# A change to a kernel

A Trainium2 kernel in Tile for eight cores. Each change is traced through the code before it is run; then its result is given, and at the end why.

## The inputs

From the reference program:

~~~python
kernel_name = 'mk_adj_preln_d1_adj_r2_a94aad'
_drawn_inputs = setup_float32
def setup_float32(seed: int=0):
    np.random.seed(seed)
    _w = jnp.asarray
    def _rec_inputs():
        import jax
        import jax.numpy as jnp
        _gk = jax.random.key(0)
        x = 7.22e-05 + 1 * jax.random.normal(jax.random.fold_in(_gk, 1), (8, 1024, 512), jnp.float32)
        _a = jax.random.bernoulli(jax.random.fold_in(_gk, 2), 0.015625, (8, 1024, 1024))
        _a = jnp.logical_or(_a, jnp.swapaxes(_a, -1, -2))
        _a = jnp.logical_or(_a, jnp.eye(1024, dtype=bool))
        _af = _a.astype(jnp.float32)
        _af = _af * jax.random.uniform(jax.random.fold_in(_gk, 3), (8, 1024, 1024), jnp.float32, 0.05, 4.42607)
        adj = _af
        return (x, adj)
    x, adj = _rec_inputs()
    def _L0_gnn_setup():
        import jax, jax.numpy as jnp
        import numpy as np
        NUM_HEADS = 16
        key = jax.random.key(0)
        ks = jax.random.split(key, 7)
        B, N, D = (16, 256, 512)
        return {'x': jax.random.normal(ks[0], (B, N, D), dtype=jnp.float32), 'spatial_encoding': jax.random.normal(ks[1], (B, N, N), dtype=jnp.float32), 'edge_encoding': jax.random.normal(ks[2], (B, N, N), dtype=jnp.float32), 'Wq': jax.random.normal(ks[3], (D, D), dtype=jnp.float32) * D ** (-0.5), 'Wk': jax.random.normal(ks[4], (D, D), dtype=jnp.float32) * D ** (-0.5), 'Wv': jax.random.normal(ks[5], (D, D), dtype=jnp.float32) * D ** (-0.5), 'Wo': jax.random.normal(ks[6], (D, D), dtype=jnp.float32) * D ** (-0.5)}
    _L0_gnn_all = _L0_gnn_setup()
    _L0_gnn_in = {k: v for k, v in _L0_gnn_all.items() if k in ('Wq', 'Wk', 'Wv', 'Wo')}
    del _L0_gnn_all
    return {'x': x, 'adj': adj, 'L0_gnn_Wq': _L0_gnn_in['Wq'], 'L0_gnn_Wk': _L0_gnn_in['Wk'], 'L0_gnn_Wv': _L0_gnn_in['Wv'], 'L0_gnn_Wo': _L0_gnn_in['Wo']}
def setup_float32(seed=0):
    import zlib
    import numpy as np
    out = dict(_drawn_inputs(seed))
    spreads = {}
    factors = {'L0_gnn_Wq': 3.331, 'L0_gnn_Wk': 3.282}
    for name, (base, spread) in spreads.items():
        noise = np.random.default_rng([zlib.crc32(name.encode()), seed]).standard_normal(out[name].shape)
        drawn = base * np.exp(spread * noise) if base else spread * noise
        out[name] = jnp.asarray(drawn.astype(out[name].dtype))
    for name, factor in factors.items():
        out[name] = (out[name] * factor).astype(out[name].dtype)
    return out
def setup_inputs():
    return {k: jnp.asarray(v).astype(jnp.bfloat16) for k, v in setup_float32(0).items()}
~~~

## The kernel

This version passes the check below.

~~~python
from concourse import mybir
import concourse.bass as bass
import concourse.masks as masks
BF = mybir.dt.bfloat16
F32 = mybir.dt.float32
ACTF = mybir.ActivationFunctionType
ALU = mybir.AluOpType
AX = mybir.AxisListType
N, D, H, HD = 1024, 512, 16, 32
NT = N // 128
KT = D // 128
HG = 4
NC2 = 512
SCALE = D ** -0.5
EPS = 1e-5
def input_shard_spec():
    ax = ("core_a", "core_b", "hbm")
    return {"x": (ax, None, None), "adj": (ax, None, None)}
def kernel(tc, ins, outs):
    nc = tc.nc
    x, adj = ins["x"], ins["adj"]
    out = outs[0]
    with (
        tc.sbuf_pool(name="const", bufs=1) as cp,
        tc.sbuf_pool(name="work", bufs=2) as wp,
        tc.sbuf_pool(name="pp", bufs=10) as pp,
        tc.psum_pool(name="ps_s", bufs=2) as ps_s,
        tc.psum_pool(name="ps_a", bufs=1) as ps_a,
        tc.psum_pool(name="ps_m", bufs=2) as ps_m,
    ):
        setup = tc.sbuf_pool(name="setup", bufs=1)
        sp = setup.__enter__()
        ident = cp.tile([128, 128], BF, name="ident")
        masks.make_identity(nc, ident[:])
        ones = cp.tile([128, 32], BF, name="ones")
        nc.vector.memset(ones[:], 1.0)
        xs = cp.tile([128, NT, D], BF, name="xs")
        xr = x[0].rearrange("(t p) d -> p t d", p=128)
        for i in range(4):
            nc.sync.dma_start(out=xs[:, 2 * i:2 * i + 2, :], in_=xr[:, 2 * i:2 * i + 2, :])
        wraw = {}
        for nm in ("Wq", "Wk", "Wv", "Wo"):
            w = sp.tile([128, KT, D], BF, name="raw" + nm)
            wr = ins["L0_gnn_" + nm][:, :].rearrange("(t p) d -> p t d", p=128)
            nc.scalar.dma_start(out=w[:], in_=wr)
            wraw[nm] = w
        adjs = sp.tile([128, NT, N], BF, name="adjs")
        ar = adj[0].rearrange("(t p) m -> p t m", p=128)
        for i in range(4):
            nc.sync.dma_start(out=adjs[:, 2 * i:2 * i + 2, :], in_=ar[:, 2 * i:2 * i + 2, :])
        st = cp.tile([128, NT, 6], F32, name="st")
        mv = cp.tile([128, NT, 2], F32, name="mv")
        for t in range(NT):
            nc.vector.bn_stats(st[:, t, :], xs[:, t, :])
            nc.vector.bn_aggr(mv[:, t, :], st[:, t, :])
        ve = cp.tile([128, NT], F32, name="ve")
        nc.vector.tensor_scalar(ve[:], mv[:, :, 1], EPS, None, op0=ALU.add)
        sd = cp.tile([128, NT], F32, name="sd")
        nc.scalar.activation(sd[:], ve[:], ACTF.Sqrt)
        rs = cp.tile([128, NT], F32, name="rs")
        nc.vector.reciprocal(rs[:], sd[:])
        hT = cp.tile([128, KT, N], BF, name="hT")
        hn = sp.tile([128, NT, D], BF, name="hn")
        for t in range(NT):
            nc.vector.tensor_scalar(hn[:, t, :], xs[:, t, :], mv[:, t, 0:1], rs[:, t:t + 1],
                                    op0=ALU.subtract, op1=ALU.mult)
        wT = {}
        def trans_w(nm):
            wt = cp.tile([128, KT, D], BF, name="T" + nm)
            for kt in range(KT):
                p = ps_m.tile([128, 512], BF, name="misc")
                for ot in range(KT):
                    nc.tensor.transpose(p[:, ot * 128:(ot + 1) * 128],
                                        wraw[nm][:, ot, kt * 128:(kt + 1) * 128], ident[:])
                nc.scalar.copy(wt[:, kt, :], p[:])
            wT[nm] = wt
        trans_w("Wq")
        trans_w("Wk")
        for kt in range(KT):
            for hf in range(2):
                p = ps_m.tile([128, 512], BF, name="misc")
                for j in range(4):
                    t = hf * 4 + j
                    nc.tensor.transpose(p[:, j * 128:(j + 1) * 128],
                                        hn[:, t, kt * 128:(kt + 1) * 128], ident[:])
                nc.vector.tensor_scalar(hT[:, kt, hf * 512:(hf + 1) * 512], p[:], 0.0, None, op0=ALU.max)
        qT = [cp.tile([128, N], BF, name=f"qT{g}") for g in range(HG)]
        kT = [cp.tile([128, N], BF, name=f"kT{g}") for g in range(HG)]
        V = [cp.tile([128, D], BF, name=f"V{t}") for t in range(NT)]
        def proj_qk(dst, nm, g, hf):
            p = ps_m.tile([128, 512], F32, name="misc")
            for kt in range(KT):
                nc.tensor.matmul(p[:], wT[nm][:, kt, g * 128:(g + 1) * 128],
                                 hT[:, kt, hf * 512:(hf + 1) * 512], start=kt == 0, stop=kt == KT - 1)
            nc.vector.tensor_copy(dst[g][:, hf * 512:(hf + 1) * 512], p[:])
        def proj_v(t):
            p = ps_m.tile([128, 512], F32, name="misc")
            for kt in range(KT):
                nc.tensor.matmul(p[:], hT[:, kt, t * 128:(t + 1) * 128], wT["Wv"][:, kt, :],
                                 start=kt == 0, stop=kt == KT - 1)
            nc.vector.tensor_copy(V[t][:], p[:])
        ET = [cp.tile([128, N], BF, name=f"ET{t}") for t in range(NT)]
        def make_E(mt):
            p = ps_m.tile([128, N], BF, name="misc")
            for t in range(NT):
                nc.tensor.transpose(p[:, t * 128:(t + 1) * 128], adjs[:, t, mt * 128:(mt + 1) * 128], ident[:])
            nc.scalar.activation(ET[mt][:], p[:], ACTF.Exp, scale=2.0)
        for hf in range(2):
            proj_qk(kT, "Wk", 0, hf)
            proj_qk(qT, "Wq", 0, hf)
        trans_w("Wv")
        for t in range(NT):
            make_E(t)
            proj_v(t)
        y = cp.tile([128, NT, D], BF, name="y")
        for c in range(N // NC2):
            oT = []
            for g in range(HG):
                if c == 0 and g + 1 < HG:
                    for hf in range(2):
                        proj_qk(kT, "Wk", g + 1, hf)
                        proj_qk(qT, "Wq", g + 1, hf)
                if c == 0 and g == 0:
                    trans_w("Wo")
                po = ps_a.tile([128, NC2], F32, name="po")
                pd = ps_a.tile([128, NC2], F32, name="pd")
                for mt in range(NT):
                    for hp in range(2):
                        ps = ps_s.tile([128, 2, NC2], F32, name="s")
                        for j in range(2):
                            h = hp * 2 + j
                            nc.tensor.matmul(ps[:, j, :], kT[g][h * 32:(h + 1) * 32, mt * 128:(mt + 1) * 128],
                                             qT[g][h * 32:(h + 1) * 32, c * NC2:(c + 1) * NC2],
                                             start=True, stop=True)
                        P = pp.tile([128, 2, NC2], BF, name="P")
                        nc.scalar.activation(P[:], ps[:], ACTF.Exp, scale=SCALE)
                        eb = ET[mt][:, c * NC2:(c + 1) * NC2].unsqueeze(1).to_broadcast([128, 2, NC2])
                        P2 = P
                        eng = nc.gpsimd if (mt % 3 == 2 and hp == 1) else nc.vector
                        eng.tensor_tensor(P2[:], P[:], eb, op=ALU.mult)
                        for j in range(2):
                            h = hp * 2 + j
                            nc.tensor.matmul(po[h * 32:(h + 1) * 32, :],
                                             V[mt][:, (g * 4 + h) * 32:(g * 4 + h + 1) * 32],
                                             P2[:, j, :], start=mt == 0, stop=mt == NT - 1)
                        for j in range(2):
                            h = hp * 2 + j
                            nc.tensor.matmul(pd[h * 32:(h + 1) * 32, :], ones[:], P2[:, j, :],
                                             start=mt == 0, stop=mt == NT - 1)
                rec = wp.tile([128, NC2], F32, name="rec")
                nc.vector.reciprocal(rec[:], pd[:])
                o = wp.tile([128, NC2], BF, name=f"o{g}")
                nc.vector.tensor_tensor(o[:], po[:], rec[:], op=ALU.mult)
                oT.append(o)
            for s in range(NC2 // 128):
                t = c * (NC2 // 128) + s
                p = ps_m.tile([128, 512], F32, name="misc")
                for g in range(HG):
                    nc.tensor.matmul(p[:], oT[g][:, s * 128:(s + 1) * 128], wT["Wo"][:, g, :],
                                     start=g == 0, stop=g == HG - 1)
                nc.vector.tensor_tensor(y[:, t, :], p[:], xs[:, t, :], op=ALU.add)
        setup.__exit__(None, None, None)
        gat = tc.sbuf_pool(name="gat", bufs=1, reuse_waits="tile")
        gp = gat.__enter__()
        every = gp.tile([128, 8, NT, D], BF, name="every")
        with tc.collective(replica_groups=[list(range(8))], shared_outs=[every[:]], sems=1) as cc:
            (recv,) = cc.sems
            inc = cc.remote_dma_broadcast_einops(every[:], y[:], remote_sem=recv, repeat="R p t d -> S p R t d")
            cc.wait_inc(recv, inc, acquire=[every[:]])
        for r in range(8):
            nc.sync.dma_start(out=out[r].rearrange("(t p) d -> p t d", p=128), in_=every[:, r])
        gat.__exit__(None, None, None)
~~~

## The check

Each version is built for the chip and then run in the instruction-level simulator with its race detector on. The run must end, and the outputs must be finite and agree with the reference within bounds. A version can fail by a data race, a semaphore race, a deadlock, NaN or inf, wrong values, a read of memory that it has not written, or a refusal by the build. The simulator fills memory that was never written with NaN and refuses most reads of bytes that still belong to an earlier tile. Tile gives a tile its slot at its first write; tiles of one tag take their slots in the order in which the code first writes them, while other ready work may be reordered; a deadlock over slots is found when the kernel is built. The race detector takes semaphore waits and drains, with what follows from them, as order. Queue order serves between TensorE's matmuls and transposes, except in the row-tile case below; on another engine it does not order a compute instruction's write after an earlier compute instruction's read, whatever the distance. It also counts as data races, when nothing orders them, two engines on one PSUM bank and 32-partition quadrant, reads included; two matmuls from different row tiles of one tiling mode into one bank and quadrant; and two Pool instructions in which different Q7 cores both read or both write the same 16 partitions, the cores being counted from each operand's start partition. A wait on an engine's compute instruction covers its earlier compute instructions. Most reads of SBUF or PSUM bytes last written under another tensor's name are refused, padding included.

## Change 1, to the kernel above

~~~diff
--- before.py
+++ after.py
@@ -5,14 +5,16 @@
 F32 = mybir.dt.float32
 ACTF = mybir.ActivationFunctionType
 ALU = mybir.AluOpType
-AX = mybir.AxisListType
+ET_ = mybir.EngineType
 N, D, H, HD = 1024, 512, 16, 32
 NT = N // 128
 KT = D // 128
 HG = 4
-NC2 = 512
+CH = 256
+NCH = N // CH
 SCALE = D ** -0.5
 EPS = 1e-5
+LAG = 4
 def input_shard_spec():
     ax = ("core_a", "core_b", "hbm")
     return {"x": (ax, None, None), "adj": (ax, None, None)}
@@ -23,142 +25,228 @@
     with (
         tc.sbuf_pool(name="const", bufs=1) as cp,
         tc.sbuf_pool(name="work", bufs=2) as wp,
-        tc.sbuf_pool(name="pp", bufs=10) as pp,
+        tc.sbuf_pool(name="pp", bufs=7) as pp,
         tc.psum_pool(name="ps_s", bufs=2) as ps_s,
         tc.psum_pool(name="ps_a", bufs=1) as ps_a,
-        tc.psum_pool(name="ps_m", bufs=2) as ps_m,
+        tc.psum_pool(name="ps_m", bufs=1) as ps_m,
     ):
         setup = tc.sbuf_pool(name="setup", bufs=1)
         sp = setup.__enter__()
-        ident = cp.tile([128, 128], BF, name="ident")
-        masks.make_identity(nc, ident[:])
-        ones = cp.tile([128, 32], BF, name="ones")
-        nc.vector.memset(ones[:], 1.0)
         xs = cp.tile([128, NT, D], BF, name="xs")
         xr = x[0].rearrange("(t p) d -> p t d", p=128)
         for i in range(4):
             nc.sync.dma_start(out=xs[:, 2 * i:2 * i + 2, :], in_=xr[:, 2 * i:2 * i + 2, :])
         wraw = {}
-        for nm in ("Wq", "Wk", "Wv", "Wo"):
-            w = sp.tile([128, KT, D], BF, name="raw" + nm)
-            wr = ins["L0_gnn_" + nm][:, :].rearrange("(t p) d -> p t d", p=128)
-            nc.scalar.dma_start(out=w[:], in_=wr)
-            wraw[nm] = w
+        for nm in ("Wk", "Wq", "Wv", "Wo"):
+            wraw[nm] = sp.tile([128, KT, D], BF, name="raw" + nm)
+        def load_w(nm, eng):
+            eng.dma_start(out=wraw[nm][:], in_=ins["L0_gnn_" + nm][:, :].rearrange("(t p) d -> p t d", p=128))
+        load_w("Wk", nc.sync)
+        load_w("Wq", nc.sync)
         adjs = sp.tile([128, NT, N], BF, name="adjs")
         ar = adj[0].rearrange("(t p) m -> p t m", p=128)
         for i in range(4):
             nc.sync.dma_start(out=adjs[:, 2 * i:2 * i + 2, :], in_=ar[:, 2 * i:2 * i + 2, :])
-        st = cp.tile([128, NT, 6], F32, name="st")
-        mv = cp.tile([128, NT, 2], F32, name="mv")
+        load_w("Wv", nc.sync)
+        load_w("Wo", nc.sync)
+        ident = cp.tile([128, 128], BF, name="ident")
+        masks.make_identity(nc, ident[:])
+        Vx = [cp.tile([128, H, HD + 1], BF, name=f"V{t}") for t in range(NT)]
         for t in range(NT):
-            nc.vector.bn_stats(st[:, t, :], xs[:, t, :])
-            nc.vector.bn_aggr(mv[:, t, :], st[:, t, :])
-        ve = cp.tile([128, NT], F32, name="ve")
-        nc.vector.tensor_scalar(ve[:], mv[:, :, 1], EPS, None, op0=ALU.add)
-        sd = cp.tile([128, NT], F32, name="sd")
-        nc.scalar.activation(sd[:], ve[:], ACTF.Sqrt)
-        rs = cp.tile([128, NT], F32, name="rs")
-        nc.vector.reciprocal(rs[:], sd[:])
+            nc.gpsimd.memset(Vx[t][:, :, HD:HD + 1], 1.0)
         hT = cp.tile([128, KT, N], BF, name="hT")
         hn = sp.tile([128, NT, D], BF, name="hn")
-        for t in range(NT):
-            nc.vector.tensor_scalar(hn[:, t, :], xs[:, t, :], mv[:, t, 0:1], rs[:, t:t + 1],
-                                    op0=ALU.subtract, op1=ALU.mult)
-        wT = {}
-        def trans_w(nm):
-            wt = cp.tile([128, KT, D], BF, name="T" + nm)
-            for kt in range(KT):
-                p = ps_m.tile([128, 512], BF, name="misc")
-                for ot in range(KT):
-                    nc.tensor.transpose(p[:, ot * 128:(ot + 1) * 128],
-                                        wraw[nm][:, ot, kt * 128:(kt + 1) * 128], ident[:])
-                nc.scalar.copy(wt[:, kt, :], p[:])
-            wT[nm] = wt
-        trans_w("Wq")
-        trans_w("Wk")
-        for kt in range(KT):
-            for hf in range(2):
-                p = ps_m.tile([128, 512], BF, name="misc")
-                for j in range(4):
-                    t = hf * 4 + j
-                    nc.tensor.transpose(p[:, j * 128:(j + 1) * 128],
-                                        hn[:, t, kt * 128:(kt + 1) * 128], ident[:])
-                nc.vector.tensor_scalar(hT[:, kt, hf * 512:(hf + 1) * 512], p[:], 0.0, None, op0=ALU.max)
+        wT = {nm: cp.tile([128, KT, D], BF, name="T" + nm) for nm in ("Wk", "Wq", "Wv", "Wo")}
         qT = [cp.tile([128, N], BF, name=f"qT{g}") for g in range(HG)]
         kT = [cp.tile([128, N], BF, name=f"kT{g}") for g in range(HG)]
-        V = [cp.tile([128, D], BF, name=f"V{t}") for t in range(NT)]
-        def proj_qk(dst, nm, g, hf):
-            p = ps_m.tile([128, 512], F32, name="misc")
-            for kt in range(KT):
-                nc.tensor.matmul(p[:], wT[nm][:, kt, g * 128:(g + 1) * 128],
-                                 hT[:, kt, hf * 512:(hf + 1) * 512], start=kt == 0, stop=kt == KT - 1)
-            nc.vector.tensor_copy(dst[g][:, hf * 512:(hf + 1) * 512], p[:])
-        def proj_v(t):
-            p = ps_m.tile([128, 512], F32, name="misc")
-            for kt in range(KT):
-                nc.tensor.matmul(p[:], hT[:, kt, t * 128:(t + 1) * 128], wT["Wv"][:, kt, :],
-                                 start=kt == 0, stop=kt == KT - 1)
-            nc.vector.tensor_copy(V[t][:], p[:])
-        ET = [cp.tile([128, N], BF, name=f"ET{t}") for t in range(NT)]
-        def make_E(mt):
-            p = ps_m.tile([128, N], BF, name="misc")
+        ET = [cp.tile([128, 2, N], BF, name=f"ET{t}") for t in range(NT // 2)]
+        y = cp.tile([128, NT, D], BF, name="y")
+        with tc.manual_schedule(engines={ET_.PE, ET_.Activation, ET_.DVE}):
+            def ln_half(hf):
+                ts = range(hf * 4, hf * 4 + 4)
+                st = wp.tile([128, 4, 6], F32, name="st")
+                mv = wp.tile([128, 4, 2], F32, name="mv")
+                for j, t in enumerate(ts):
+                    nc.vector.bn_stats(st[:, j, :], xs[:, t, :])
+                for j, t in enumerate(ts):
+                    nc.vector.bn_aggr(mv[:, j, :], st[:, j, :])
+                ve = wp.tile([128, 4], F32, name="ve")
+                nc.vector.tensor_scalar(ve[:], mv[:, :, 1], EPS, None, op0=ALU.add)
+                sd = wp.tile([128, 4], F32, name="sd")
+                nc.scalar.activation(sd[:], ve[:], ACTF.Sqrt)
+                rs = wp.tile([128, 4], F32, name="rs")
+                nc.vector.reciprocal(rs[:], sd[:])
+                for j, t in enumerate(ts):
+                    nc.vector.tensor_scalar(hn[:, t, :], xs[:, t, :], mv[:, j, 0:1], rs[:, j:j + 1],
+                                            op0=ALU.subtract, op1=ALU.mult)
+            def trans_h(hf):
+                p = ps_s.tile([128, KT, 512], BF, name="s")
+                for j in range(4):
+                    for kt in range(KT):
+                        t = hf * 4 + j
+                        nc.tensor.transpose(p[:, kt, j * 128:(j + 1) * 128],
+                                            hn[:, t, kt * 128:(kt + 1) * 128], ident[:])
+                nc.vector.tensor_scalar(hT[:, :, hf * 512:(hf + 1) * 512], p[:], 0.0, None, op0=ALU.max)
+            def trans_w(nm, pool, name, copy):
+                p = pool.tile([128, KT, 512], BF, name=name)
+                for kt in range(KT):
+                    for ot in range(KT):
+                        nc.tensor.transpose(p[:, kt, ot * 128:(ot + 1) * 128],
+                                            wraw[nm][:, ot, kt * 128:(kt + 1) * 128], ident[:])
+                copy(wT[nm][:], p[:])
+            def trans_w_part(nm, kh):
+                p = ps_m.tile([128, 2, 512], BF, name="misc")
+                for k2 in range(2):
+                    for ot in range(KT):
+                        kt = kh * 2 + k2
+                        nc.tensor.transpose(p[:, k2, ot * 128:(ot + 1) * 128],
+                                            wraw[nm][:, ot, kt * 128:(kt + 1) * 128], ident[:])
+                nc.vector.tensor_copy(wT[nm][:, kh * 2:kh * 2 + 2, :], p[:])
+            def proj_qk(dst, nm, g, hf):
+                p = ps_m.tile([128, 512], F32, name="misc")
+                for kt in range(KT):
+                    nc.tensor.matmul(p[:], wT[nm][:, kt, g * 128:(g + 1) * 128],
+                                     hT[:, kt, hf * 512:(hf + 1) * 512], start=kt == 0, stop=kt == KT - 1)
+                nc.vector.tensor_copy(dst[g][:, hf * 512:(hf + 1) * 512], p[:])
+            def proj_v(t):
+                p = ps_m.tile([128, H, HD], F32, name="misc")
+                for kt in range(KT):
+                    nc.tensor.matmul(p[:], hT[:, kt, t * 128:(t + 1) * 128], wT["Wv"][:, kt, :],
+                                     start=kt == 0, stop=kt == KT - 1)
+                nc.vector.tensor_copy(Vx[t][:, :, 0:HD], p[:])
+            def make_E(tp):
+                p = ps_s.tile([128, 2, N], BF, name="s")
+                for j in range(2):
+                    mt = tp * 2 + j
+                    for t in range(NT):
+                        nc.tensor.transpose(p[:, j, t * 128:(t + 1) * 128],
+                                            adjs[:, t, mt * 128:(mt + 1) * 128], ident[:])
+                nc.scalar.activation(ET[tp][:], p[:], ACTF.Exp, scale=2.0)
+            ln_half(0)
+            ln_half(1)
+            trans_w("Wk", ps_s, "s", nc.scalar.copy)
+            trans_w("Wq", ps_s, "s", nc.scalar.copy)
+            trans_h(0)
+            trans_h(1)
+            proj_qk(kT, "Wk", 0, 0)
+            proj_qk(qT, "Wq", 0, 0)
+            proj_qk(kT, "Wk", 0, 1)
+            for tp in range(NT // 2):
+                make_E(tp)
+            trans_w("Wv", ps_s, "s", nc.scalar.copy)
+            phases = [(c, g) for g in range(HG) for c in (0, 1)] + [(c, g) for c in (2, 3) for g in range(HG)]
+            tiles = [(c, g, tp, h) for c, g in phases for tp in range(NT // 2) for h in range(4)]
+            units = [tiles[i:i + 3] for i in range(0, len(tiles), 3)]
+            NU = len(units)
+            upos = {t: i // 3 for i, t in enumerate(tiles)}
+            fill = []
             for t in range(NT):
-                nc.tensor.transpose(p[:, t * 128:(t + 1) * 128], adjs[:, t, mt * 128:(mt + 1) * 128], ident[:])
-            nc.scalar.activation(ET[mt][:], p[:], ACTF.Exp, scale=2.0)
-        for hf in range(2):
-            proj_qk(kT, "Wk", 0, hf)
-            proj_qk(qT, "Wq", 0, hf)
-        trans_w("Wv")
-        for t in range(NT):
-            make_E(t)
-            proj_v(t)
-        y = cp.tile([128, NT, D], BF, name="y")
-        for c in range(N // NC2):
-            oT = []
+                fill.append(lambda t=t: proj_v(t))
+            fill.append(lambda: proj_qk(kT, "Wk", 1, 0))
+            fill.append(lambda: proj_qk(qT, "Wq", 1, 0))
+            fill.append(lambda: proj_qk(kT, "Wk", 1, 1))
+            for g in range(2, HG):
+                fill.append(lambda g=g: proj_qk(kT, "Wk", g, 0))
+                fill.append(lambda g=g: proj_qk(qT, "Wq", g, 0))
+                fill.append(lambda g=g: proj_qk(kT, "Wk", g, 1))
+            fill.append(lambda: trans_w_part("Wo", 0))
+            fill.append(lambda: trans_w_part("Wo", 1))
             for g in range(HG):
-                if c == 0 and g + 1 < HG:
-                    for hf in range(2):
-                        proj_qk(kT, "Wk", g + 1, hf)
-                        proj_qk(qT, "Wq", g + 1, hf)
-                if c == 0 and g == 0:
-                    trans_w("Wo")
-                po = ps_a.tile([128, NC2], F32, name="po")
-                pd = ps_a.tile([128, NC2], F32, name="pd")
-                for mt in range(NT):
-                    for hp in range(2):
-                        ps = ps_s.tile([128, 2, NC2], F32, name="s")
-                        for j in range(2):
-                            h = hp * 2 + j
-                            nc.tensor.matmul(ps[:, j, :], kT[g][h * 32:(h + 1) * 32, mt * 128:(mt + 1) * 128],
-                                             qT[g][h * 32:(h + 1) * 32, c * NC2:(c + 1) * NC2],
-                                             start=True, stop=True)
-                        P = pp.tile([128, 2, NC2], BF, name="P")
-                        nc.scalar.activation(P[:], ps[:], ACTF.Exp, scale=SCALE)
-                        eb = ET[mt][:, c * NC2:(c + 1) * NC2].unsqueeze(1).to_broadcast([128, 2, NC2])
-                        P2 = P
-                        eng = nc.gpsimd if (mt % 3 == 2 and hp == 1) else nc.vector
-                        eng.tensor_tensor(P2[:], P[:], eb, op=ALU.mult)
-                        for j in range(2):
-                            h = hp * 2 + j
-                            nc.tensor.matmul(po[h * 32:(h + 1) * 32, :],
-                                             V[mt][:, (g * 4 + h) * 32:(g * 4 + h + 1) * 32],
-                                             P2[:, j, :], start=mt == 0, stop=mt == NT - 1)
-                        for j in range(2):
-                            h = hp * 2 + j
-                            nc.tensor.matmul(pd[h * 32:(h + 1) * 32, :], ones[:], P2[:, j, :],
-                                             start=mt == 0, stop=mt == NT - 1)
-                rec = wp.tile([128, NC2], F32, name="rec")
-                nc.vector.reciprocal(rec[:], pd[:])
-                o = wp.tile([128, NC2], BF, name=f"o{g}")
-                nc.vector.tensor_tensor(o[:], po[:], rec[:], op=ALU.mult)
-                oT.append(o)
-            for s in range(NC2 // 128):
-                t = c * (NC2 // 128) + s
+                fill.append(lambda g=g: proj_qk(qT, "Wq", g, 1))
+            state = {"P": {}, "po": None, "on": None, "oT": {}}
+            def do_S(u):
+                ps = ps_s.tile([128, 3, 2, CH], F32, name="s")
+                n = len(units[u])
+                for k in range(2):
+                    for j, (c, g, tp, h) in enumerate(units[u]):
+                        mt = tp * 2 + k
+                        nc.tensor.matmul(ps[:, j, k, :], kT[g][h * 32:(h + 1) * 32, mt * 128:(mt + 1) * 128],
+                                         qT[g][h * 32:(h + 1) * 32, c * CH:(c + 1) * CH],
+                                         start=k == 0, stop=k == 1, skip_group_check=True)
+                P = pp.tile([128, 3, 2, CH], BF, name="P")
+                nc.scalar.activation(P[:, 0:n], ps[:, 0:n], ACTF.Exp, scale=SCALE)
+                state["P"][u] = P
+            def do_mult(u):
+                P = state["P"][u]
+                eng = nc.gpsimd if (u % 4 == 3) else nc.vector
+                j = 0
+                while j < len(units[u]):
+                    c, g, tp, h = units[u][j]
+                    e = j
+                    while e < len(units[u]) and units[u][e][:3] == (c, g, tp):
+                        e += 1
+                    eb = ET[tp][:, :, c * CH:(c + 1) * CH]
+                    if e - j > 1:
+                        eb = eb.unsqueeze(1).to_broadcast([128, e - j, 2, CH])
+                        eng.tensor_tensor(P[:, j:e], P[:, j:e], eb, op=ALU.mult)
+                    else:
+                        eng.tensor_tensor(P[:, j], P[:, j], eb, op=ALU.mult)
+                    j = e
+            def do_AV(u):
+                P = state["P"].pop(u)
+                for j, (c, g, tp, h) in enumerate(units[u]):
+                    if tp == 0 and h == 0:
+                        state["po"] = ps_a.tile([128, 2, 4, HD + 1], F32, name="po")
+                    po = state["po"]
+                    for k in range(2):
+                        mt = tp * 2 + k
+                        for nt in range(2):
+                            nc.tensor.matmul(po[:, nt, h, :], P[:, j, k, nt * 128:(nt + 1) * 128],
+                                             Vx[mt][:, g * 4 + h, :],
+                                             start=(mt == 0 and h == 0 and nt == 0),
+                                             stop=(mt == NT - 1 and h == 3 and nt == 1),
+                                             skip_group_check=True)
+                    if tp == NT // 2 - 1 and h == 3:
+                        end_phase(c, g)
+            def end_phase(c, g):
+                po = state["po"]
+                rec = wp.tile([128, 2, 4], F32, name="rec")
+                nc.vector.reciprocal(rec[:], po[:, :, :, HD])
+                on = wp.tile([128, 2, 4, HD], BF, name="on")
+                nc.vector.tensor_tensor(on[:], po[:, :, :, 0:HD],
+                                        rec[:].unsqueeze(3).to_broadcast([128, 2, 4, HD]), op=ALU.mult)
+                pend.append((1, lambda: phase_T(c, g, on)))
+            def phase_T(c, g, on):
+                p = ps_m.tile([128, 2, 128], BF, name="misc")
+                for nt in range(2):
+                    nc.tensor.transpose(p[:, nt, :], on[:, nt].rearrange("p h d -> p (h d)"), ident[:])
+                oT = wp.tile([128, 2, 128], BF, name=f"oT{c % 2}{g}")
+                nc.vector.tensor_copy(oT[:], p[:])
+                state["oT"][c, g] = oT
+                if g == HG - 1:
+                    oTs = {k: state["oT"].pop((c, k)) for k in range(HG)}
+                    for nt in range(2):
+                        pend.append((1 + nt, lambda nt=nt: out_proj(c, nt, oTs)))
+            def out_proj(c, nt, oTs):
+                t = c * 2 + nt
                 p = ps_m.tile([128, 512], F32, name="misc")
                 for g in range(HG):
-                    nc.tensor.matmul(p[:], oT[g][:, s * 128:(s + 1) * 128], wT["Wo"][:, g, :],
+                    nc.tensor.matmul(p[:], oTs[g][:, nt, :], wT["Wo"][:, g, :],
                                      start=g == 0, stop=g == HG - 1)
                 nc.vector.tensor_tensor(y[:, t, :], p[:], xs[:, t, :], op=ALU.add)
+            pend = []
+            def run_pend(force=False):
+                global_list = pend[:]
+                pend.clear()
+                for d, job in global_list:
+                    if d <= 0 or force:
+                        job()
+                    else:
+                        pend.append((d - 1, job))
+            for u in range(NU + LAG):
+                if u < NU:
+                    do_S(u)
+                if u >= LAG:
+                    do_AV(u - LAG)
+                run_pend()
+                if u < NU:
+                    do_mult(u)
+                    if fill:
+                        fill.pop(0)()
+                        if u < 3 and fill:
+                            fill.pop(0)()
+            while pend:
+                run_pend(True)
         setup.__exit__(None, None, None)
         gat = tc.sbuf_pool(name="gat", bufs=1, reuse_waits="tile")
         gp = gat.__enter__()
~~~

### Trace

1. The diff, in order.
- Constants: `AX` is dropped; `ET_`, `CH = 256`, `NCH`, `LAG = 4` come in.
- Pools: `pp` goes from 10 to 7 slots, `ps_m` from 2 to 1.
- Loads: all on `nc.sync`; `ident` is built later; `ones` is gone; `Vx` tiles `[128, 16, 33]` get a ones column from `nc.gpsimd.memset`.
- `ET` becomes four tiles `[128, 2, N]`; `wT`, `qT`, `kT`, `y` are made up front.
- `tc.manual_schedule` pins PE, Activation and DVE order; layer norm runs in halves; transposes use tag `s`.
- Attention runs in units of three tiles; `fill` and `pend` hold late work; `po` is now `[128, 2, 4, 33]` and `pd` is gone.
- Output: `phase_T` transposes `on` into `oT`, and `out_proj` writes `y`.

2. PSUM space. Tag `s`: the largest tile is `[128, 3, 2, 256]` F32, 6144 B or 3 banks; two slots make 6. `po` is 264 * 4 = 1056 B, one bank. `misc` is at most 2048 B, one bank. The sum is 8 of 8 banks, so it fits exactly.

3. SBUF. Const: `xs` 8 KiB, `Vx` 8 * 1056 B, `hT` 8, `wT` 16, `qT` 8, `kT` 8, `ET` 16, `y` 8: about 81 KiB. `pp` is 7 * 3072 B = 21 KiB, `work` about 10 KiB. `setup` is 40 KiB and `gat` 64 KiB, one after the other. About 176 KiB against roughly 208 is far from the limit.

4. Do different row tiles meet in one bank in `do_S`? Row tile is `h`, output is `ps[:, j, k, :]` at byte j * 2048 + k * 1024, so bank j. Unit 0 has h = 0, 1, 2 in banks 0, 1, 2; unit 1 has h = 3, 0, 1. Both k of one j use the same `h`. The slot returns two units later, after the `activation` that read it. No two row tiles share a bank unordered.

5. Accumulation bits there: `start=k == 0` clears bank j, then k = 1 writes other columns without start. The Trainium skill's PSUM page says a matmul without the first flag overwrites where the bit is clear. Those columns are clear, hence they are overwritten correctly.

6. `po`: the only start is mt 0, h 0, nt 0. It clears the bank in all four quadrants, since M is 128. The next write, nt 1, finds clear bits and overwrites; k = 1 then adds at h = 0; h = 1 at mt 0 overwrites its own 33 columns. All later mt add. No second start occurs before `end_phase`, so no partial sum is lost.

7. A unit can straddle phases: 16 tiles per phase, so unit 5 holds tiles 15, 16, 17. In `do_AV` tile 15 (tp 3, h 3) calls `end_phase` before tile 16 allocates the new `po`. The reciprocal and multiply on DVE are therefore emitted before the next first write, which waits on the single slot. DVE work ahead of them needs only work emitted earlier.

8. Unit count: 256 tiles give NU = 86, the last with one tile. `P[:, 0:n]` and `ps[:, 0:n]` use n = 1, and `do_mult` and `do_AV` loop over one entry. Unwritten thirds are never read.

9. Are fills early enough? Units 0 to 2 pop two, later units one. V0, V1 at u 0; V2, V3 at u 1; V4, V5 at u 2; V6 at u 3; V7 at u 4. AV(0) runs at u 4 and needs V0, V1; tp 3 begins at tile 12, unit 4, AV at u 8. Group 1 projections end at u 7 and are needed at tile 32, unit 10. Group 2 ends at u 10, needed at unit 21; group 3 at u 13, needed at unit 32. `Wo` ends at u 15, before `out_proj` of c 0 (phase 6 ends in unit 37). Second halves of `qT` end at u 19, needed at tile 128, unit 42. The 23 entries are all popped.

10. Slot deadlock under fixed order? Unit u takes a P slot; AV(u - 7) was emitted at iteration u - 3, so five to seven slots suffice. `misc` has one slot: each user writes on PE and is read on DVE before the next user in code order. `oT00` is used by c 0 and c 2 with two slots. Pinned orders all follow one code order, and Pool first-writes no slot in the loop. No cycle forms.

11. `pend`: `phase_T` enters with delay 1 and runs the next iteration; it appends `out_proj` with 1 and 2. `c, g, on` are function arguments and `nt=nt` is bound, so no late binding. At the end u = 89 handles AV(85), and the `while` forces the remaining jobs. t = c * 2 + nt covers 0 to 7, so every row of `y` is written.

12. Operands. `eb` has three free dimensions at most: (0, n), (1024, 2), (1, 256); `po[:, :, :, 0:HD]` likewise. The skill's scalar-operand page names three 3-D patterns for tensor-tensor, with partitions counted apart on the SBUF page. Pool touches `P`, `ET` and `Vx`, all SBUF. The DVE multiply has one PSUM input, `po`; `rec` is SBUF.

13. `proj_v` writes `p[:]` as `[128, 16, 32]` from a `[128, 512]` moving operand. Would the shapes be refused? Both hold 512 elements per partition in one bank; no printed line demands equal rank. A small doubt remains here.

14. Values: `Vx[..., 32]` is 1.0, so column 32 of `po` is the sum of the weighted P, the former `pd`. `on` is [n, (h d)]; its transpose is [(h d), n], the old `o` layout. The Pool multiply at u % 4 == 3 precedes AV four iterations later through the tile's dependency; its one or two pieces cover disjoint j.

15. Tail: `every` overlays `setup`, whose last reader is `trans_w_part("Wo", 1)` at u 15; the pool's `reuse_waits="tile"` and the collective are unchanged.

16. Weighing: no fault was followed to an end. The riskiest new access is the one-bank `po` with a single start, closed by `start=(mt == 0 and h == 0 and nt == 0)` coming first in every phase. The residual doubt is a builder refusal of an operand shape. The forecast is a pass.

Verdict before the run: it passes the check (chance of passing: 81 in 100).

### Result

The version passed the check.

## Why change 1 passed

A near version read memory that it had not written, or went out of bounds:

~~~text
concourse.bass_interp.WorkerFailure: Worker process crashed during simulation: 1 (exit code 1), 2 (exit code 1), 3 (exit code 1), 4 (exit code 1), 5 (exit code 1), 6 (exit code 1), 7 (exit code 1), 8 (exit code 1)
Worker 1 raised RuntimeError: Attempt to read data for sbuf tensor kT1_165 (id: 32) accessed memory that's uninitialized
(The other workers' errors are in this exception's `raised`, and on stderr.)
~~~

From that version to this one:

~~~diff
--- before.py
+++ after.py
@@ -135,5 +135,6 @@
                 make_E(tp)
             trans_w("Wv", ps_s, "s", nc.scalar.copy)
-            tiles = [(c, g, tp, h) for c in range(NCH) for g in range(HG) for tp in range(NT // 2) for h in range(4)]
+            phases = [(c, g) for g in range(HG) for c in (0, 1)] + [(c, g) for c in (2, 3) for g in range(HG)]
+            tiles = [(c, g, tp, h) for c, g in phases for tp in range(NT // 2) for h in range(4)]
             units = [tiles[i:i + 3] for i in range(0, len(tiles), 3)]
             NU = len(units)
@@ -210,9 +211,9 @@
                 for nt in range(2):
                     nc.tensor.transpose(p[:, nt, :], on[:, nt].rearrange("p h d -> p (h d)"), ident[:])
-                oT = wp.tile([128, 2, 128], BF, name=f"oT{g}")
+                oT = wp.tile([128, 2, 128], BF, name=f"oT{c % 2}{g}")
                 nc.vector.tensor_copy(oT[:], p[:])
-                state["oT"][g] = oT
+                state["oT"][c, g] = oT
                 if g == HG - 1:
-                    oTs = dict(state["oT"])
+                    oTs = {k: state["oT"].pop((c, k)) for k in range(HG)}
                     for nt in range(2):
                         pend.append((1 + nt, lambda nt=nt: out_proj(c, nt, oTs)))
~~~

The easiest place to break is the work queue `fill`: `do_S(u)` reads `kT[g]` and `qT[g]` at the top of an iteration, while `fill.pop(0)()` emits their projections at its end. Two entries are popped at u 0 to 2 and one afterwards, so the eight `proj_v` jobs end at u 4, and `kT1` half 0, `qT1` half 0 and `kT1` half 1 come at u 5, 6 and 7.

The near version walked `for c in range(NCH) for g in range(HG)`. Group 1 then started at tile 16, which is in unit 5, so `do_S(5)` read `kT1` before the same iteration emitted its first write. Its message names `kT1_165` as uninitialized.

The line `phases = [(c, g) for g in range(HG) for c in (0, 1)] + ...` keeps group 0 for 32 tiles. Group 1 starts in unit 10, group 2 in unit 21 (written by u 10), group 3 in unit 32 (written by u 13). The second `qT` halves end at u 19, and c 2 starts in unit 42. Chunks 0 and 1 use only `qT` columns 0 to 511, which is half 0.

Since c 0 and c 1 now interleave, the key `state["oT"][c, g]` keeps their outputs apart. The rule, from the check and the message, is that bytes must be written before they are read.

On a chip. No chip run of this version is shown, and a pass in the simulator leaves that open.

The trace in hindsight. The forecast was right. Step 9 decided it: its pop count puts the group 1 projections at u 7 against a first use in unit 10, and the other deadlines recount the same. Step 16 instead ranked `po` as the riskiest access; step 6 closes that soundly.

Step 1 says "transposes use tag `s`"; `trans_w_part` and `phase_T` transpose into `misc`. The bank sum is unaffected.

Step 13 rested on a guess about the builder, that unequal ranks are accepted for `p[:]` as `[128, 16, 32]`; the pass settles that the build accepts it. It also settles the exact fit of eight PSUM banks in step 2.

To carry over. When a kernel defers producers into a queue popped once per iteration, number the iteration of each pop and of each first use, noting whether the use comes before the pop inside the iteration. Repeat this whenever the order of the consuming tiles changes.
